# Scratch destinations of the Scalar engine's accumulating activations: output-weight row sums and second-layernorm squares

A Trainium2 kernel in raw Bass, reviewed for correctness before it was run.

## The reference

~~~python
import numpy as np
import jax
import jax.numpy as jnp
def _softmax(x, axis=-1):
    return jax.nn.softmax(x, axis=axis)
def _gelu(x):
    return jax.nn.gelu(x, approximate=True)
def _silu(x):
    return jax.nn.silu(x)
def _sigmoid(x):
    return jax.nn.sigmoid(x)
def _layernorm(x, axis=-1, eps=1e-05):
    m = jnp.mean(x, axis=axis, keepdims=True)
    v = jnp.var(x, axis=axis, keepdims=True)
    return (x - m) / jnp.sqrt(v + eps)
def _scatter_add(tgt, idx, src, axis=0):
    return tgt.at[idx].add(src)
def _segment_sum(src, seg, n):
    return jax.ops.segment_sum(src, seg, n)
kernel_name = 'mk_xattn_ffn_d1_seqx_r4_3e3110'
def setup_inputs(seed: int=0):
    np.random.seed(seed)
    _w = jnp.asarray
    def _rec_inputs():
        import jax
        import jax.numpy as jnp
        _rk = jax.random.key(seed)
        x = 7.22e-05 + 1 * jax.random.normal(jax.random.fold_in(_rk, 1), (1, 2048, 256), jnp.float32)
        _lenS = 2048 - jax.random.randint(jax.random.fold_in(_rk, 7), (1,), 0, max(1, 2048 // 4) + 1, jnp.int32)
        _lenS2 = 1601 - jax.random.randint(jax.random.fold_in(_rk, 8), (1,), 0, max(1, 1601 // 4) + 1, jnp.int32)
        _ctx_1024P = jax.random.normal(jax.random.fold_in(_rk, 11), (1, 16, 256), jnp.float32)
        _ctx_1024c = jax.random.dirichlet(jax.random.fold_in(_rk, 511), 0.3 * jnp.ones((16,), jnp.float32), (1, 1601))
        _ctx_1024t = jnp.einsum('bsk,bkd->bsd', _ctx_1024c, _ctx_1024P)
        _ctx_1024t = _ctx_1024t * jax.lax.rsqrt(jnp.mean(jnp.square(_ctx_1024t)) + 1e-12) * 0.953939
        ctx_1024 = 4.13588e-05 + 0.999923 * (_ctx_1024t + 0.3 * jax.random.normal(jax.random.fold_in(_rk, 611), (1, 1601, 256), jnp.float32))
        return (x, ctx_1024)
    x, ctx_1024 = _rec_inputs()
    def _L0_xattn_setup():
        import math
        import jax, jax.numpy as jnp
        import numpy as np
        H = 16
        D_MODEL = 256
        DK = D_MODEL // H
        K_FACTOR = 2
        def _time_delay_agg_inference(v, corr):
            B, _, _, L = v.shape
            top_k = min(int(K_FACTOR * math.log(L)), L)
            mean_value = jnp.mean(corr, axis=(1, 2))
            weights, delay = jax.lax.top_k(mean_value, top_k)
            tmp_corr = jax.nn.softmax(weights, axis=-1)
            idx = (delay[:, :, None] + jnp.arange(L)) % L
            gathered = jnp.take_along_axis(v[:, None], idx[:, :, None, None, :], axis=-1)
            return jnp.einsum('bk,bkhdl->bhdl', tmp_corr, gathered)
        key = jax.random.key(seed)
        ks = jax.random.split(key, 11)
        B, L, D = (4, 512, D_MODEL)
        s = 1.0 / math.sqrt(D)
        return {'queries': jax.random.normal(ks[0], (B, L, D), jnp.float32), 'keys': jax.random.normal(ks[1], (B, L, D), jnp.float32), 'values': jax.random.normal(ks[2], (B, L, D), jnp.float32), 'Wq': jax.random.normal(ks[3], (D, H * DK), jnp.float32) * s, 'bq': jnp.zeros((H * DK,), jnp.float32), 'Wk': jax.random.normal(ks[4], (D, H * DK), jnp.float32) * s, 'bk': jnp.zeros((H * DK,), jnp.float32), 'Wv': jax.random.normal(ks[5], (D, H * DK), jnp.float32) * s, 'bv': jnp.zeros((H * DK,), jnp.float32), 'Wo': jax.random.normal(ks[6], (H * DK, D), jnp.float32) * s, 'bo': jnp.zeros((D,), jnp.float32)}
    _L0_xattn_all = _L0_xattn_setup()
    _L0_xattn_in = {k: v for k, v in _L0_xattn_all.items() if k in ('Wq', 'bq', 'Wk', 'bk', 'Wv', 'bv', 'Wo', 'bo')}
    del _L0_xattn_all
    def _L0_ffn_setup():
        import jax, jax.numpy as jnp
        import numpy as np
        def _ste(w, w_q):
            return w + jax.lax.stop_gradient(w_q - w)
        def quantize_w8_per(w, axis):
            amax = jnp.clip(jnp.max(jnp.abs(w), axis=axis, keepdims=True), 1e-08, None)
            scale = 127.0 / amax
            w_q = jnp.clip(jnp.round(w * scale), -128.0, 127.0) / scale
            return _ste(w, w_q)
        def quantize_a16(x):
            amax = jnp.clip(jnp.max(jnp.abs(x)), 1e-08, None)
            scale = 32767.0 / amax
            x_q = jnp.clip(jnp.round(x * scale), -32768.0, 32767.0) / scale
            return _ste(x, x_q)
        key = jax.random.key(seed)
        k1, k2, k3 = jax.random.split(key, 3)
        d_model, d_ff = (256, 1024)
        x = jax.random.normal(k1, (4, 512, d_model), dtype=jnp.float32)
        W_in = jax.random.normal(k2, (d_model, d_ff), dtype=jnp.float32) / np.sqrt(d_model)
        b_in = jnp.zeros((d_ff,), dtype=jnp.float32)
        W_out = jax.random.normal(k3, (d_ff, d_model), dtype=jnp.float32) / np.sqrt(d_ff)
        b_out = jnp.zeros((d_model,), dtype=jnp.float32)
        return {'x': x, 'W_in': W_in, 'b_in': b_in, 'W_out': W_out, 'b_out': b_out}
    _L0_ffn_all = _L0_ffn_setup()
    _L0_ffn_in = {k: v for k, v in _L0_ffn_all.items() if k in ('W_in', 'b_in', 'W_out', 'b_out')}
    del _L0_ffn_all
    return {'x': x, 'ctx_1024': ctx_1024, 'L0_xattn_Wq': _L0_xattn_in['Wq'], 'L0_xattn_bq': _L0_xattn_in['bq'], 'L0_xattn_Wk': _L0_xattn_in['Wk'], 'L0_xattn_bk': _L0_xattn_in['bk'], 'L0_xattn_Wv': _L0_xattn_in['Wv'], 'L0_xattn_bv': _L0_xattn_in['bv'], 'L0_xattn_Wo': _L0_xattn_in['Wo'], 'L0_xattn_bo': _L0_xattn_in['bo'], 'L0_ffn_W_in': _L0_ffn_in['W_in'], 'L0_ffn_b_in': _L0_ffn_in['b_in'], 'L0_ffn_W_out': _L0_ffn_in['W_out'], 'L0_ffn_b_out': _L0_ffn_in['b_out']}
def reference(x, ctx_1024, L0_xattn_Wq, L0_xattn_bq, L0_xattn_Wk, L0_xattn_bk, L0_xattn_Wv, L0_xattn_bv, L0_xattn_Wo, L0_xattn_bo, L0_ffn_W_in, L0_ffn_b_in, L0_ffn_W_out, L0_ffn_b_out):
    import jax
    import jax.numpy as jnp
    def _L0_xattn_ref(queries, keys, values, Wq, bq, Wk, bk, Wv, bv, Wo, bo):
        import math
        import jax, jax.numpy as jnp
        import numpy as np
        H = 16
        D_MODEL = 256
        DK = D_MODEL // H
        K_FACTOR = 2
        def _time_delay_agg_inference(v, corr):
            B, _, _, L = v.shape
            top_k = min(int(K_FACTOR * math.log(L)), L)
            mean_value = jnp.mean(corr, axis=(1, 2))
            weights, delay = jax.lax.top_k(mean_value, top_k)
            tmp_corr = jax.nn.softmax(weights, axis=-1)
            idx = (delay[:, :, None] + jnp.arange(L)) % L
            gathered = jnp.take_along_axis(v[:, None], idx[:, :, None, None, :], axis=-1)
            return jnp.einsum('bk,bkhdl->bhdl', tmp_corr, gathered)
        B, Lq, _ = queries.shape
        Lk = keys.shape[1]
        q = (queries @ Wq + bq).reshape(B, Lq, H, DK)
        k = (keys @ Wk + bk).reshape(B, Lk, H, DK)
        v = (values @ Wv + bv).reshape(B, Lk, H, DK)
        if Lq > Lk:
            pad = ((0, 0), (0, Lq - Lk), (0, 0), (0, 0))
            k = jnp.pad(k, pad)
            v = jnp.pad(v, pad)
        else:
            k = k[:, :Lq]
            v = v[:, :Lq]
        qt = jnp.transpose(q, (0, 2, 3, 1))
        kt = jnp.transpose(k, (0, 2, 3, 1))
        vt = jnp.transpose(v, (0, 2, 3, 1))
        qf = jnp.fft.rfft(qt)
        kf = jnp.fft.rfft(kt)
        c = qf.real * kf.real + 1j * -(qf.imag * kf.imag)
        corr = jnp.fft.irfft(c, n=Lq).astype(qt.dtype)
        agg = _time_delay_agg_inference(vt, corr)
        out = jnp.transpose(agg, (0, 3, 1, 2)).reshape(B, Lq, H * DK)
        return out @ Wo + bo
    def _L0_ffn_ref(x, W_in, b_in, W_out, b_out):
        import jax, jax.numpy as jnp
        import numpy as np
        def _ste(w, w_q):
            return w + jax.lax.stop_gradient(w_q - w)
        def quantize_w8_per(w, axis):
            amax = jnp.clip(jnp.max(jnp.abs(w), axis=axis, keepdims=True), 1e-08, None)
            scale = 127.0 / amax
            w_q = jnp.clip(jnp.round(w * scale), -128.0, 127.0) / scale
            return _ste(w, w_q)
        def quantize_a16(x):
            amax = jnp.clip(jnp.max(jnp.abs(x)), 1e-08, None)
            scale = 32767.0 / amax
            x_q = jnp.clip(jnp.round(x * scale), -32768.0, 32767.0) / scale
            return _ste(x, x_q)
        W_in_sim = quantize_w8_per(W_in, axis=0)
        W_out_sim = quantize_w8_per(W_out, axis=1)
        x_sim = quantize_a16(x)
        hidden = jax.nn.gelu(x_sim @ W_in_sim + b_in, approximate=False)
        hidden_sim = quantize_a16(hidden)
        out = hidden_sim @ W_out_sim + b_out
        return out
    x = x + _L0_xattn_ref(_layernorm(x, axis=-1), ctx_1024, ctx_1024, L0_xattn_Wq, L0_xattn_bq, L0_xattn_Wk, L0_xattn_bk, L0_xattn_Wv, L0_xattn_bv, L0_xattn_Wo, L0_xattn_bo)
    x = x + _L0_ffn_ref(_layernorm(x, axis=-1), L0_ffn_W_in, L0_ffn_b_in, L0_ffn_W_out, L0_ffn_b_out)
    return x
_drawn_inputs = setup_inputs
def setup_inputs(seed=0):
    import zlib
    import numpy as np
    out = dict(_drawn_inputs(seed))
    spreads = {'L0_xattn_bq': (0.0, 0.1),
     'L0_xattn_bk': (0.0, 0.1),
     'L0_xattn_bv': (0.0, 0.1),
     'L0_xattn_bo': (0.0, 0.1),
     'L0_ffn_b_in': (0.0, 0.1),
     'L0_ffn_b_out': (0.0, 0.1)}
    factors = {}
    for name, (base, spread) in spreads.items():
        noise = np.random.default_rng([zlib.crc32(name.encode()), seed]).standard_normal(out[name].shape)
        drawn = base * np.exp(spread * noise) if base else spread * noise
        out[name] = jnp.asarray(drawn.astype(out[name].dtype))
    for name, factor in factors.items():
        out[name] = (out[name] * factor).astype(out[name].dtype)
    return out
~~~

## The kernel before

This version failed with a data race:

~~~text
RaceCondition: Single-core race (core 0)
WRITE(arena) without proper synchronization with prior op WRITE(arena) which is Activation instruction #30, but this WRITE is only synchronized with Activation instructions through #23.
Prior Instruction I-255 : ACT Activation wait:S[ld_wv]>=32 out=[dt.float32@arena_set+24576:[[36864, 128], [1, 256]], dt.float32@sm_set+11:[[795, 128], [1, 1]]] in=[dt.float32@arena_set+26112:[[36864, 128], [1, 256]], 0, 1, 0] func=ActivationFunctionType.Copy 
Current Instruction I-256 : ACT Activation out=[dt.float32@arena_set+24576:[[36864, 128], [1, 256]], dt.float32@sm_set+12:[[795, 128], [1, 1]]] in=[dt.float32@arena_set+26368:[[36864, 128], [1, 256]], 0, 1, 0] func=ActivationFunctionType.Copy  update:S[act_link]++1
~~~

Parts that the change does not touch are left out, as marked.

~~~python
import concourse.bass as bass
from concourse import mybir
from contextlib import ExitStack
import numpy as np
T = 2048
TC = 1601
D = 256
FF = 1024
NA, NB = 128, 16
NS, NG, NJ = 64, 16, 4
NM = 32
TOPK = int(2 * np.log(T))
AF = TC // NB
NC = 112
def shape_tables():
    a, b = np.arange(NA), np.arange(NB)
    F = np.zeros((NA, NS, 2))
    for s in range(NS):
        F[:, s, 0] = np.cos(2 * np.pi * ((s * a) % NA) / NA)
        F[:, s, 1] = -np.sin(2 * np.pi * ((s * a) % NA) / NA)
    F[:, 0, 1] = 1.0 - 2.0 * (a % 2)
    U = np.zeros((NS, NM, NB, 2))
    V = np.zeros((NS, NM, NB, 2))
    sign = np.ones((NS, NM))
    for s in range(NS):
        for m in range(NM):
            k, part = m // 2, m % 2
            if s:
                f, w = s + NA * k, 2
            elif k == 0:
                f, w, part, src = (T // 2) * part, 1, 0, 0
            elif k < 8:
                f, w, src = NA * k, 2, 0
            else:
                f, w, src = NA // 2 + NA * (k - 8), 2, 1
            th = 2 * np.pi * ((f * b) % T) / T
            c, n = np.cos(th), -np.sin(th)
            if s:
                U[s, m, :, 0], U[s, m, :, 1] = (c, -n) if part == 0 else (n, c)
            else:
                U[s, m, :, src] = c if part == 0 else n
            V[s, m] = U[s, m] * w / T
            if part:
                sign[s, m] = 1.0 if f > T // 2 else -1.0
    P = V * (sign / D)[:, :, None, None]
    UR, UI, W = np.zeros_like(U), np.zeros_like(U), np.zeros_like(V)
    for m in range(NM):
        UR[:, m], UI[:, m] = U[:, m - m % 2], U[:, m - m % 2 + 1]
        W[:, m] = -V[:, m + 1] if m % 2 == 0 else V[:, m - 1]
    UR[0, 1], UI[0, 0:2], W[0, 0:2] = U[0, 1], 0, 0
    rows = [AF + 1 if x < TC - AF * NB else AF for x in range(NB)]
    ind = np.stack([F[0:rows[x]].sum(0) for x in range(NB)], 1)
    def by_row(x):
        return x.reshape(NG, NJ, NM, 32).transpose(1, 2, 0, 3).reshape(128, -1)
    out = {
        "F": F.reshape(NA, 128),
        "IB": np.tile(np.concatenate([ind[:, 1].ravel(), ind[:, 0].ravel(), ind[0, :, :].ravel()])[None], (128, 1)),
        "UT": U.reshape(NG, NJ, NM, 32).transpose(1, 3, 0, 2).reshape(128, -1),
        "IND": ind.reshape(NG, 128).T,
        "U": by_row(U), "P": by_row(P),
        "FR": np.concatenate([F.reshape(NA, NG, NJ, 2).transpose(2, 1, 3, 0).reshape(NS, 256), np.zeros((64, 256))], 0),
        "FQ": np.concatenate([F.reshape(NA, NG, NJ, 2).transpose(2, 1, 3, 0).reshape(NJ, NG, 256), np.zeros((NJ, NG, 256))], 1).reshape(128, 256),
        "J": np.kron(np.eye(NJ), np.ones((NM, NG))),
        "JT": np.concatenate([np.kron(np.eye(NJ), np.ones((NG, NM))), np.zeros((64, 128))], 0),
        "G": np.concatenate([np.tile(np.eye(NG), (NJ, 1)), np.zeros((64, NG))], 0),
        "UR": by_row(UR), "UI": by_row(UI), "V": by_row(V), "W": by_row(W),
        "FT": F.transpose(1, 2, 0).reshape(128, NA),
        "I": np.eye(128),
        "L": np.triu(np.ones((128, 128)), 1),
        "DK": np.concatenate([np.kron(np.eye(NB), np.ones((1, NB))), np.zeros((112, 256))], 0),
        "FS": F.reshape(NA, NG, NJ, 2).transpose(0, 3, 2, 1).reshape(NA, 128),
    }
    at, pos = {}, 0
    for k, x in out.items():
        at[k] = (pos, pos + x.shape[1])
        pos += x.shape[1]
    return np.concatenate(list(out.values()), 1).astype(np.float32), at
def build(nc, x, ctx_in, wqT, wkT, wvT, wo, winT, wout, cols, rows, tab, out, at):
    f32, bf16, f16 = mybir.dt.float32, mybir.dt.bfloat16, mybir.dt.float16
    ALU, ACT, AX = mybir.AluOpType, mybir.ActivationFunctionType, mybir.AxisListType
    MAGIC = 12582912.0
    TAKEN = -3.3e38
    NCONST = tab.shape[1]
    es = ExitStack()
    with es:
        SL = 4096
        arena = es.enter_context(nc.sbuf_tensor("arena", [128, 9 * SL], f32))
        def slot(n, cols=SL, skip=0):
            return arena[:, n * SL + skip:n * SL + skip + cols]
        xs = slot(0)
        cx = slot(1)
        xh = slot(2)
        DW = D + 1
        vh = arena[:, 2 * SL:2 * SL + NG * DW]
        vmo = slot(4, 512).rearrange("p (g c) -> p g c", g=NG)
        dg = slot(3, 2048, 2048).rearrange("p (b c) -> p b c", b=NB)
        xt = slot(3)
        BU = slot(4, 2048).rearrange("p (g c) -> p g c", g=NG)
        NM_ = slot(4, 2048, 2048).rearrange("p (g c) -> p g c", g=NG)
        BUT = slot(6, 2048).rearrange("p (g c) -> p g c", g=NG)
        MIX = slot(6, 2048, 2048).rearrange("p (g c) -> p g c", g=NG)
        ct = slot(5)
        steps = slot(4, 2048, 2048)
        junk = slot(6, 256)
        qt = slot(7)
        wraw = slot(8)
        H = arena[:, 1 * SL:5 * SL].rearrange("p (f t) -> p f t", f=8)
        Hhi = arena[:, 6 * SL:8 * SL].bitcast(f16).rearrange("p (f t) -> p f t", f=8)
        Hlo5 = slot(5).bitcast(f16).rearrange("p (f t) -> p f t", f=4)
        Hlo8 = slot(8).bitcast(f16).rearrange("p (f t) -> p f t", f=4)
        yhi = slot(5, 2048).bitcast(bf16).rearrange("p (h t) -> p h t", h=2)
        ylo = slot(5, 2048, 2048).bitcast(bf16).rearrange("p (h t) -> p h t", h=2)
        def sb(name, shape, dt=f32):
            return es.enter_context(nc.sbuf_tensor(name, shape, dt))
        tabs = sb("tabs", [128, NCONST])
        def tb(name, p=128):
            return tabs[0:p, at[name][0]:at[name][1]]
        def tb3(name):
            return tb(name).rearrange("p (g c) -> p g c", g=NG)
        wqT_s, wkT_s, wvT_s, wo_s = (slot(6, 512, 512 * i).rearrange("p (h n) -> p h n", h=2) for i in range(4))
        wqk, wvo = sb("wqk", [128, 2, D]), sb("wvo", [128, 2, DW])
        wox = slot(6, 2 * DW, 2560).rearrange("p (h n) -> p h n", h=2)
        dcr = sb("dcr", [128, 2, 32])
        qrow = sb("qrow", [1, 32])
        bvo = sb("bvo", [128, DW])
        um = sb("um", [128, NM])
        bvb = slot(6, 256, 2304).rearrange("p (h n) -> p h n", h=2)
        winq = sb("winq", [128, 2, FF], bf16)
        woutq = sb("woutq", [128, 8, D], f16)
        colv = sb("colv", [128, 16])
        rowv = sb("rowv", [128, D])
        scr = sb("scr", [128, 4, 1024])
        scr16 = scr[:].rearrange("p n c -> p (n c)").bitcast(mybir.dt.int16)\
                      .rearrange("p (n c two) -> p n c two", n=4, two=2)[:, :, :, 0]
        winq_t = wraw[:, 0:1024].bitcast(bf16).rearrange("p (f d) -> p f d", f=8)
        wtmp = scr[:, 3, 0:2 * D].rearrange("p (n c) -> p n c", n=2)
        gram = scr[:, 0, 0:512].rearrange("p (g c) -> p g c", g=NG)
        pr1 = scr[:, 0, 512:1024].rearrange("p (g c) -> p g c", g=NG)
        pr2 = scr[:, 1, 0:512].rearrange("p (g c) -> p g c", g=NG)
        own = scr[0:NS, 1, 512:1024]
        ins = sb("ins", [NS, NM])
        sm = sb("sm", [128, 795])
        sq = [0]
        def small(n, p=128):
            sq[0] += n
            return sm[0:p, sq[0] - n:sq[0]]
        eps, one, posM, negM, mhalf, ve = *(small(1) for _ in range(5)), small(4)
        wqb = small(2)
        ws, wm2, nmb, boc = small(2), small(2), small(1), small(2)
        mv2 = small(32).rearrange("p (b k) -> p b k", b=NB)
        axm, mm, m2 = small(16), small(16), small(16)
        st = small(96).rearrange("p (b k) -> p b k", b=NB)
        mv = small(32).rearrange("p (b k) -> p b k", b=NB)
        sd, rs, nt, nmr = small(16), small(16), small(16), small(16)
        warm = small(2)
        ab, mean, ex, wn, eq, pre, gone = (small(16) for _ in range(7))
        negmx, zr, rz, eqrow, neq = (small(1) for _ in range(5))
        m16 = small(16, NB)
        v16, exv, eqv = small(16), small(16), small(16)
        cand = scr[0:NB, 2, 0:256]
        left = scr[0:NB, 2, 256:256 + 128]
        left2 = scr[:, 2, 512:512 + 256]
        r1, r2 = small(16), small(16)
        wx, wm, wom = small(8), small(8), small(8)
        rf, hrf, wg, rwg = small(8), small(8), small(1), small(1)
        ss1, ss2 = small(8), small(8)
        ym, hm, am, yb, hb = small(16), small(17), small(1), small(1), small(1)
        ysc, hsc, sc1, sc2 = small(1), small(1), small(8), small(1)
        a1, a2, a3 = small(1, 1), small(1, 1), small(1, 1)
        ones = sb("ones", [128, 128])
        inv = sb("inv", [1, 128])
        identb = sb("identb", [128, 128], bf16)
        ps = es.enter_context(nc.psum_tensor("ps", [128, 8, 512], f32))
        def sem(name):
            return es.enter_context(nc.semaphore(name))
        names = ("ld_F ld_ib ld_wqk ld_tab ld_wv ld_win ld_wout ld_col ld_row "
                 "pe dve_link act_link pool_const bu_ready z_a z_d bt_zero x2b_ready nz_ready "
                 "xh_a xh_d steps_1 steps_ready dc_zero qt_ready wqk_ready wqb_ready dc_ready wvo_ready bvo_ready bvb_ready gram_a gram_d ab_ready own_ready "
                 "ss1_ready ss2_ready wt_ready woutq_ready mean_ready cand_ready v16_ready ex_ready eq_ready wn_ready "
                 "w1_ready vh_ready mix_ready bt_ready w2_ready nm_ready os_a os_d tr_a x2_ready sd_ready wox_ready boc_ready vmo_zero vmo_ready um_ready mm_ready m2_ready xc_ready var_d var_a dg_p dg_d "
                 "var_ready rs_ready yt_ready am_ready a1_ready ysc_ready winq_ready "
                 "wom_ready wg_ready rf_ready yu_ready yhi_ready yq_ready h_ready hm_ready ha_ready hsc_ready "
                 "yq_scale hhi_first hu_a hu_d hu_p nm_a nm_c hhi_ready hq_ready o_ready out_done ct_ready ones_ready rs2_ready pool_chain xt_a xt_d identb_ready").split()
        S = {n: sem(n) for n in names}
        ld_ctx = [sem(f"ld_ctx{i}") for i in range(4)]
        ld_half = [sem(f"ld_half{i}") for i in range(2)]
        ld_xs = [sem(f"ld_x{i}") for i in range(4)]
        order = []
        order += [("HT", 0)] + [("CD", i) for i in range(8)] + [("GG", 0), ("SM", 0)]
        order += [("QP", i) for i in range(8)] + [("XD", i) for i in range(8)]
        order += [("GR", i) for i in range(4)] + [("UU", 0), ("WVO", 0), ("WVO", 1), ("IN", 0), ("BVO", 0)]
        order += [("ME", 0), ("TM", 0), ("VP", 0), ("VP", 1), ("BC", 0), ("VP", 2), ("VP", 3), ("EQ", 0), ("VP", 4), ("VP", 5)]
        order += [("WB", 0), ("WB", 1), ("W1", 0), ("W2", 0)] + [("VP", i) for i in range(6, 12)]
        order += [("MX", 0), ("MX", 1)] + [("VP", i) for i in range(12, 16)]
        order += [("OO", i) for i in range(4)] + [("MX", 2), ("MX", 3)]
        order += [("OO", i) for i in range(4, 8)] + [("TR", 0), ("TR", 1)]
        for i in range(6):
            order += [("IV", i), ("TR", i + 2)]
        order += [("IV", 6), ("IV", 7), ("UM", 0)]
        for i in range(0, 8, 2):
            order += [("TY", i), ("TY", i + 1)] + ([("MM", 0)] if i == 0 else []) + [("HT", 1 + i // 2)]
        order += [("AM1", 0), ("AM2", 0), ("HT", 5)]
        order += [("M1", i) for i in range(8)] + [("WG1", 0)] + [("M1", i) for i in range(8, 16)] + [("WG2", 0)]
        order += [("M1", i) for i in range(16, 32)] + [("HT", 6), ("HM1", 0), ("HM2", 0), ("HT", 7)]
# ... lines 205 to 242 left out
        ACT_SQUARES = (3, 3, 2, 2)
        DVE_ROUNDS = (0, 1, 3, 7, 11)
        POOL_ROUNDS = (5, 9, 13)
# ... lines 246 to 265 left out
        def _(sp):
# ... lines 267 to 274 left out
            sp.dma_start(tb("IB"), tab[:, at["IB"][0]:at["IB"][1]]).then_inc(S["ld_ib"], 16)
            x3 = x[0].rearrange("(a b) d -> a (b d)", b=NB)
            for i in range(4):
                sp.dma_start(xs[:, 1024 * i:1024 * i + 1024], x3[:, 1024 * i:1024 * i + 1024]).then_inc(ld_xs[i], 16)
            sp.dma_start(wvT_s, wvT.rearrange("(h p) n -> p h n", p=128)).then_inc(S["ld_wv"], 16)
            sp.dma_start(wo_s, wo.rearrange("(h p) n -> p h n", p=128)).then_inc(S["ld_wv"], 16)
            sp.dma_start(tabs[:, at["UT"][0]:NCONST], tab[:, at["UT"][0]:NCONST]).then_inc(S["ld_tab"], 16)
            sp.dma_start(rowv[:], rows[0:1, :].to_broadcast([128, D])).then_inc(S["ld_row"], 16)
# ... lines 283 to 300 left out
        def _(pool):
# ... lines 302 to 311 left out
            g.memset(posM, MAGIC)
            g.memset(negM, -MAGIC)
            g.memset(eps, 1e-5)
            g.memset(mhalf, -0.5)
            g.memset(dcr[:], 0.0)
            g.memset(qrow[:], 0.0).then_inc(S["dc_zero"], 1)
            g.memset(BU, 0.0).then_inc(S["pool_const"], 1)
            pool.wait_ge(S["ld_ib"], 16)
            s4 = steps.rearrange("p (s b r) -> p b s r", b=NB, r=2)
            g.tensor_copy(s4[:, 1:NB], tb("IB")[:, 0:128].rearrange("p (s r) -> p s r", r=2).unsqueeze(1).to_broadcast([128, NB - 1, NS, 2]))\
             .then_inc(S["steps_1"], 1)
            g.tensor_copy(s4[:, 0], tb("IB")[:, 128:256].rearrange("p (s r) -> p s r", r=2)).then_inc(S["steps_ready"], 1)
            pool.wait_ge(S["ld_tab"], 16)
            g.tensor_copy(identb[:], tb("I")).then_inc(S["identb_ready"], 1)
            pool.wait_ge(S["identb_ready"], 1)
            pool.wait_ge(S["qt_ready"], 8)
            g.memset(NM_, 0.0).then_inc(S["nz_ready"], 1)
            x3 = xs.rearrange("p (b d) -> p b d", b=NB)
            pool.wait_ge(S["xh_a"], 4)
            pool.wait_ge(S["xh_d"], 2)
            for b in range(NB):
                g.tensor_scalar(x3[:, b, :], x3[:, b, :], mv[:, b, 0:1], None, ALU.subtract).then_inc(S["xc_ready"], 1)
            pool.wait_ge(S["xc_ready"], NB)
            pool.wait_ge(S["ab_ready"], 1)
            g.memset(vmo, 0.0).then_inc(S["vmo_zero"], 1)
            pool.wait_ge(S["vmo_zero"], 1)
            filled(pool, "BVO", 0)
            g.memset(BUT, 0.0).then_inc(S["bt_zero"], 1)
            pool.wait_ge(S["bt_zero"], 1)
            pool.wait_ge(S["vh_ready"], NG)
            g.tensor_copy(arena[:, 4 * SL:4 * SL + 16 * 33:33], vh[:, D::DW]).then_inc(S["vmo_ready"], 1)
            for k in range(3):
                q = slice(4 * k, 4 * k + 4)
                pool.wait_ge(S["var_a"], sum(ACT_SQUARES[:k + 1]))
                pool.wait_ge(S["var_d"], k + 1)
                chain(g.tensor_scalar(ve, mv2[:, q, 1], 1e-5, None, ALU.add))
                chain(g.tensor_tensor(rs[:, q], ve, mhalf.to_broadcast([128, 4]), ALU.pow))
                chain(g.tensor_tensor(nt[:, q], rs[:, q], rs[:, q], ALU.mult))
                chain(g.tensor_tensor(nt[:, q], nt[:, q], ve, ALU.mult))
                chain(g.tensor_scalar(nt[:, q], nt[:, q], -0.5, 1.5, ALU.mult, ALU.add))
                g.tensor_tensor(rs[:, q], rs[:, q], nt[:, q], ALU.mult).then_inc(S["rs2_ready"], 1)
                pool.wait_ge(S["rs2_ready"], k + 1)
                for b in range(4 * k, 4 * k + 4):
                    g.tensor_scalar(dg[:, b, :], tb("I"), rs[:, b:b + 1], None, ALU.mult).then_inc(S["dg_p"], 1)
            pool.wait_ge(S["mm_ready"], 1)
            chain(g.tensor_tensor(m2, mm, mv[:, :, 0], ALU.add))
            g.tensor_scalar(m2, m2, nmb, None, ALU.subtract).then_inc(S["m2_ready"], 1)
            pool.wait_ge(S["m2_ready"], 1)
            pool.wait_ge(S["ld_row"], 16)
            pool.wait_ge(S["yq_ready"], 4)
            chain(g.tensor_tensor(x3, x3, m2.unsqueeze(2).to_broadcast([128, NB, D]), ALU.add))
            g.tensor_tensor(x3, x3, rowv[:].unsqueeze(1).to_broadcast([128, NB, D]), ALU.add).then_inc(S["x2b_ready"], 1)
            pool.wait_ge(S["hsc_ready"], 1)
            for n in POOL_ROUNDS:
                pool.wait_ge(S["hq_ready"], n - 3)
                g.tensor_scalar(scr[:, n % 4, :], piece(H, n), hsc, MAGIC, ALU.mult, ALU.add).then_inc(S["hu_p"], 1)
        def spectrum(h, q):
            return cx[:, h * 2048:(h + 1) * 2048].rearrange("p (b s r) -> p b s r", b=NB, r=2)[:, :, 16 * q:16 * q + 16]
        def constant_bin(h):
            return cx[:, h * 2048:(h + 1) * 2048:128]
        def spread(buf, h, bq):
            v = buf[:, h * 2048:(h + 1) * 2048].rearrange("p (s b r) -> p b s r", b=NB, r=2)
            return v[:, 4 * bq:4 * bq + 4]
        @block.scalar
        def _(act):
            a = nc.scalar
            linked = [0]
            def link(ins_):
                linked[0] += 1
                ins_.then_inc(S["act_link"], 1)
                act.wait_ge(S["act_link"], linked[0])
            act.dma_start(colv[:], cols).then_inc(S["ld_col"], 16)
            act.wait_ge(S["pool_const"], 1)
            a.activation(warm[:, 0:1], one, ACT.Sqrt)
            for i in range(8):
                filled(act, "CD", i)
                a.copy(spread(ct, i % 2, i // 2), bank("CD", i).rearrange("p (b s r) -> p b s r", b=4, r=2)).then_inc(S["ct_ready"], 1)
            x3 = xs.rearrange("p (b d) -> p b d", b=NB)
            xh3 = xh.rearrange("p (b d) -> p b d", b=NB)
            filled(act, "GG", 0)
            a.copy(wqk[:].rearrange("p h n -> p (h n)"), bank("GG", 0)).then_inc(S["wqk_ready"], 1)
            filled(act, "SM", 0)
            sm_ = bank("SM", 0)
            a.copy(wqb, sm_[:, 0:2]).then_inc(S["wqb_ready"], 1)
            act.wait_ge(S["dc_zero"], 1)
            for k in range(2):
                a.mul(dcr[:, k, 0:32:2], sm_[:, 2 + k:3 + k].to_broadcast([128, NB]), float(NA))
            a.mul(qrow[0:1, 0:32:2], sm_[0:1, 4:5].to_broadcast([1, NB]), float(NA)).then_inc(S["dc_ready"], 1)
            def normalise_x(k):
                act.wait_ge(S["var_ready"], k + 1)
                a.activation(sd[:, 8 * k:8 * k + 8], mv[:, 8 * k:8 * k + 8, 1], ACT.Sqrt, bias=eps).then_inc(S["sd_ready"], 1)
                act.wait_ge(S["rs_ready"], k + 1)
                for b in range(8 * k, 8 * k + 6):
                    ins_ = a.activation(xh3[:, b, :], x3[:, b, :], ACT.Identity, bias=nmr[:, b:b + 1], scale=rs[:, b:b + 1])
                    if b % 8 in (3, 5):
                        ins_.then_inc(S["xh_a"], 1)
            normalise_x(0)
            normalise_x(1)
            act.wait_ge(S["ld_wv"], 32)
            for k in range(2):
                ins_ = a.activation(junk, wo_s[:, k, :], ACT.Copy, accum_out=ws[:, k:k + 1])
            link(ins_)
            link(a.mul(wm2, ws, -1.0 / D))
            for k in range(2):
                a.activation(wox[:, k, 0:D], wo_s[:, k, :], ACT.Identity, bias=wm2[:, k:k + 1])
            a.mul(wox[:, :, D], ws, 1.0 / D).then_inc(S["wox_ready"], 1)
            for i in range(0, 8, 2):
                filled(act, "XD", i)
                a.copy(spread(xt, 0, i // 2), bank("XD", i).rearrange("p (b s r) -> p b s r", b=4, r=2)).then_inc(S["xt_a"], 1)
            act.wait_ge(S["ld_tab"], 16)
            for j in range(NJ):
                q = slice(32 * j, 32 * j + 32)
                a.copy(BU[q, :, q], tb3("UT")[q]).then_inc(S["bu_ready"], 1)
            win3 = wraw[:, 0:2048].rearrange("p (f d) -> p f d", f=8)
            wou3 = wraw[:, 2048:4096].rearrange("p (f d) -> p f d", f=8)
            def quantise(w3, scales, to, f):
                for k in range(2):
                    ins_ = a.activation(wtmp[:, k], w3[:, f + k, :], ACT.Identity, bias=posM, scale=scales[:, f + k:f + k + 1])
                link(ins_)
                for k in range(2):
                    ins_ = a.activation(to[:, f + k, :], wtmp[:, k], ACT.Identity, bias=negM)
                link(ins_)
                return ins_
            act.wait_ge(S["ss1_ready"], 1)
            quantise(win3, ss1, winq_t, 0)
            for i in range(4):
                filled(act, "GR", i)
                for j in (0, 1):
                    q = slice(32 * j, 32 * j + 32)
                    ins_ = a.copy(gram[q, 4 * i:4 * i + 4, :],
                                  bank("GR", i).rearrange("p (g c) -> p g c", g=4)[q, :, q])
                ins_.then_inc(S["gram_a"], 1)
                if i < 2:
                    quantise(win3, ss1, winq_t, 2 * i + 2)
            quantise(win3, ss1, winq_t, 6)
            a.copy(warm[:, 1:2], one).then_inc(S["wt_ready"], 1)
            for h in range(2):
                filled(act, "WVO", h)
                a.copy(wvo[:, h, :], bank("WVO", h)[:, 0:DW]).then_inc(S["wvo_ready"], 1)
            filled(act, "BVO", 0)
            a.copy(bvo[:], bank("BVO", 0)[:, 0:DW]).then_inc(S["bvo_ready"], 1)
            link(a.activation(warm, bank("BVO", 0)[:, DW:DW + 2], ACT.Copy, scale=-1.0 / D, accum_out=nmb))
            a.activation(boc, colv[:, 14:16], ACT.Identity, bias=nmb).then_inc(S["boc_ready"], 1)
            act.wait_ge(S["ss2_ready"], 1)
            for f in range(0, 4, 2):
                quantise(wou3, ss2, woutq, f)
            act.wait_ge(S["bt_zero"], 1)
            for j in range(NJ):
                q = slice(32 * j, 32 * j + 32)
                a.copy(BUT[q, :, q], tb3("U")[q]).then_inc(S["bt_ready"], 1)
            a.activation(warm[:, 0:1], one, ACT.Exp)
            act.wait_ge(S["v16_ready"], 1)
            link(a.mul(negmx, v16[:, 0:1], -1.0))
            a.activation(exv[:, 0:TOPK], v16[:, 0:TOPK], ACT.Exp, bias=negmx, accum_out=zr)
            a.activation(ex, mean, ACT.Exp, bias=negmx).then_inc(S["ex_ready"], 1)
            for f in range(4, 8, 2):
                quantise(wou3, ss2, woutq, f)
            a.copy(warm[:, 1:2], one).then_inc(S["woutq_ready"], 1)
            for i in range(2):
                filled(act, "WB", i)
                a.copy(winq[:, i, :], bank("WB", i).bitcast(bf16)).then_inc(S["winq_ready"], 1)
            def mixed(*units):
                for i in units:
                    filled(act, "MX", i)
                    a.copy(MIX[:, 4 * i:4 * i + 4, :].rearrange("p g c -> p (g c)"), bank("MX", i)).then_inc(S["mix_ready"], 1)
            def place(h):
                act.wait_ge(S["nm_c"], h + 1)
                gs = slice(8 * h, 8 * h + 8)
                for j in (0, 1):
                    q = slice(32 * j, 32 * j + 32)
                    ins_ = a.copy(NM_[q, gs, q], pr1[q, gs])
                ins_.then_inc(S["nm_a"], 1)
            place(0)
            mixed(0, 1)
            place(1)
            for i in range(0, 8, 2):
                if i == 4:
                    mixed(2, 3)
                filled(act, "OO", i)
                ins_ = a.copy(spectrum(0, i // 2), bank("OO", i).rearrange("p (s b r) -> p b s r", b=NB, r=2))
                if i == 0:
                    ins_.then_inc(S["z_a"], 1)
                    act.wait_ge(S["z_a"], 1)
                    ins_ = a.activation(constant_bin(0), constant_bin(0), ACT.Identity, bias=boc[:, 0:1])
                ins_.then_inc(S["os_a"], 1)
            a.activation(warm[:, 0:1], one, ACT.Sqrt)
            def transposed(k):
                for i in (2 * k, 2 * k + 1):
                    filled(act, "TY", i)
                    a.copy(qt.rearrange("p (h t) -> p h t", h=2)[:, :, 256 * i:256 * i + 256],
                           bank("TY", i).rearrange("p (h t) -> p h t", h=2)).then_inc(S["yt_ready"], 1)
            def turned(i):
                filled(act, "TR", i)
                a.copy(ct[:, 512 * i:512 * i + 512], bank("TR", i)).then_inc(S["tr_a"], 1)
            def squares(k):
                for b in range(4 * k, 4 * k + ACT_SQUARES[k]):
                    act.wait_ge(S["x2_ready"], b // 2 + 1)
                    a.activation(junk, x3[:, b, :], ACT.Square, scale=1.0 / 16, accum_out=mv2[:, b, 1:2]).then_inc(S["var_a"], 1)
            for i in range(4):
                turned(i)
            squares(0)
            turned(4)
            turned(5)
            turned(6)
            squares(1)
            turned(7)
            filled(act, "UM", 0)
            a.copy(um[:], bank("UM", 0)[:, 0:NM]).then_inc(S["um_ready"], 1)
            squares(2)
            transposed(0)
            squares(3)
            act.wait_ge(S["var_a"], sum(ACT_SQUARES))
            act.wait_ge(S["var_d"], 4)
            a.activation(sd[:, 12:16], mv2[:, 12:16, 1], ACT.Sqrt, bias=eps).then_inc(S["sd_ready"], 1)
            filled(act, "MM", 0)
            a.copy(mm, bank("MM", 0)[:, 0:NB]).then_inc(S["mm_ready"], 1)
            a.activation(warm[:, 1:2], one, ACT.Gelu)
            transposed(1)
            transposed(2)
            transposed(3)
            act.wait_ge(S["yq_scale"], 1)
            act.wait_ge(S["yt_ready"], 8)
            yt3 = qt.rearrange("p (h t) -> p h t", h=2)
            for h in range(2):
                a.mul(yhi[:, h, 0:512], yt3[:, h, 0:512], ysc).then_inc(S["yhi_ready"], 1)
            for c in range(1, 4):
                a.mul(yhi[:, :, 512 * c:512 * c + 512], yt3[:, :, 512 * c:512 * c + 512], ysc)\
                 .then_inc(S["yhi_ready"], 1)
            act.wait_ge(S["ysc_ready"], 1)
            for n in range(32):
                c, f = n // 8, n % 8
                filled(act, "M1", n)
                a.activation(H[:, f, 512 * c:512 * c + 512], bank("M1", n), ACT.Gelu,
                             bias=colv[:, 6 + f:7 + f], scale=sc1[:, f:f + 1]).then_inc(S["h_ready"], 1)
            act.wait_ge(S["hsc_ready"], 1)
            def rounded(n):
                if n >= 4:
                    act.wait_ge(S["hq_ready"], n - 3)
                a.activation(scr[:, n % 4, :], piece(H, n),
                             ACT.Identity, bias=posM, scale=hsc).then_inc(S["hu_a"], 1)
            def high(n):
                if n == 0:
                    a.mul(piece(Hhi, 0)[:, 0:512], piece(H, 0)[:, 0:512], hrf[:, 0:1]).then_inc(S["hhi_first"], 1)
                    a.mul(piece(Hhi, 0)[:, 512:1024], piece(H, 0)[:, 512:1024], hrf[:, 0:1]).then_inc(S["hhi_ready"], 1)
                    return
                a.mul(piece(Hhi, n), piece(H, n), hrf[:, n % 8:n % 8 + 1]).then_inc(S["hhi_ready"], 1)
            for n in range(16):
                high(n)
                if n < 15 and n + 1 not in DVE_ROUNDS + POOL_ROUNDS:
                    rounded(n + 1)
        @block.vector
        def _(dve):
            v = nc.vector
            linked = [0]
            def link(ins_):
                linked[0] += 1
                ins_.then_inc(S["dve_link"], 1)
                dve.wait_ge(S["dve_link"], linked[0])
            x3 = xs.rearrange("p (b d) -> p b d", b=NB)
            xh3 = xh.rearrange("p (b d) -> p b d", b=NB)
            def vproj(*units):
                for i in units:
                    filled(dve, "VP", i)
                    v.scalar_tensor_tensor(out=vh[:, DW * i:DW * i + DW], in0=bvo[:], scalar=tb("IND")[:, i:i + 1],
                                           in1=bank("VP", i)[:, 0:DW], op0=ALU.mult, op1=ALU.add).then_inc(S["vh_ready"], 1)
            def spread_bins(dst, src):
                return v.tensor_tensor(dst.rearrange("s (g b r) -> s g b r", g=NG, r=2),
                                       src[0:NS, 0:NM].rearrange("s (r b) -> s b r", r=2).unsqueeze(1).to_broadcast([NS, NG, NB, 2]),
                                       tb("G", NS).unsqueeze(2).unsqueeze(3).to_broadcast([NS, NG, NB, 2]), ALU.mult)
            def normalise_x(k):
                dve.wait_ge(S["sd_ready"], k + 1)
                reciprocal_root(v, 8 * k, 8 * k + 8, link, v.reciprocal(rs[:, 8 * k:8 * k + 8], sd[:, 8 * k:8 * k + 8])).then_inc(S["rs_ready"], 1)
                for b in range(8 * k + 6, 8 * k + 8):
                    ins_ = v.tensor_scalar(xh3[:, b, :], x3[:, b, :], mv[:, b, 0:1], rs[:, b:b + 1], ALU.subtract, ALU.mult)
                ins_.then_inc(S["xh_d"], 1)
            dve.wait_ge(S["ld_col"], 16)
            v.tensor_copy(bvb, colv[:, 4:6].unsqueeze(2).to_broadcast([128, 2, 128])).then_inc(S["bvb_ready"], 1)
            def statistics_x(i):
                dve.wait_ge(ld_xs[i], 16)
                for b in range(4 * i, 4 * i + 4):
                    ins_ = v.bn_stats(st[:, b, :], x3[:, b, :])
                if i % 2:
                    link(ins_)
                    for b in range(4 * i - 4, 4 * i + 4):
                        ins_ = v.bn_aggr(mv[:, b, :], st[:, b, :])
                    ins_.then_inc(S["var_ready"], 1)
            def projected(i):
                h, c = i // 4, i % 4
                filled(dve, "QP", i)
                v.scalar_tensor_tensor(out=qt[:, h * 2048 + c * 512:h * 2048 + c * 512 + 512], in0=steps[:, 512 * c:512 * c + 512],
                                       scalar=wqb[:, h:h + 1], in1=bank("QP", i), op0=ALU.mult, op1=ALU.add).then_inc(S["qt_ready"], 1)
            statistics_x(0)
            statistics_x(1)
            dve.wait_ge(S["wqb_ready"], 1)
            dve.wait_ge(S["steps_1"], 1)
            dve.wait_ge(S["steps_ready"], 1)
            projected(0)
            dve.wait_ge(S["var_ready"], 1)
# ... lines 610 to 715 left out
            def statistics(k):
# ... lines 717 to 722 left out
                for b in own_:
                    ins_ = v.bn_stats(st[:, b, :], x3[:, b, :])
                link(ins_)
                for b in own_:
                    ins_ = v.bn_aggr(mv2[:, b, :], st[:, b, :])
                ins_.then_inc(S["var_d"], 1)
            def largest(k):
                return v.tensor_reduce(axm[:, 4 * k:4 * k + 4], x3[:, 4 * k:4 * k + 4, :], AX.X, ALU.max, apply_absolute_value=True)
            dve.wait_ge(S["xc_ready"], NB)
            statistics(0)
# ... lines 733 to 740 left out
            link(v.reciprocal(r, sd[:, 12:16]))
            link(v.scalar_tensor_tensor(out=n_, in0=mv2[:, 12:16, 1], scalar=1e-5, in1=r, op0=ALU.add, op1=ALU.mult))
            link(v.scalar_tensor_tensor(out=n_, in0=n_, scalar=-0.5, in1=r, op0=ALU.mult, op1=ALU.mult))
            v.scalar_tensor_tensor(out=r, in0=n_, scalar=1.5, in1=r, op0=ALU.add, op1=ALU.mult).then_inc(S["rs_ready"], 1)
# ... lines 745 to 826 left out
        def _(pe):
            t = nc.tensor
            F = tb("F")
# ... lines 830 to 1123 left out
def kernel(x, ctx_1024, L0_xattn_Wq, L0_xattn_bq, L0_xattn_Wk, L0_xattn_bk, L0_xattn_Wv, L0_xattn_bv,
# ... lines 1125 to 1141 left out
    aps = {k: nc.dram_tensor(k + "_dram", v.shape, mybir.dt.from_np(v.dtype), kind="ExternalInput").ap()
           for k, v in arrays.items()}
    out = nc.dram_tensor("out_dram", (1, T, D), mybir.dt.float32, kind="ExternalOutput").ap()
# ... lines 1145 to 1148 left out
~~~

## The change

The Scalar engine computes row sums of Wo and sums of squares of the mean-free residual through `accum_out`; the elementwise results are thrown away. The change gives each of these activations its own scratch area, so that no two of them write the same bytes and none has to wait for the one before. The Wo sums go to two 256-column fp32 pieces in an unused part of slot 6. The squares go to sixteen bf16 rows laid over the dead `BUT` half of that slot.

~~~diff
--- before.py
+++ after.py
@@ -100,9 +100,9 @@
         BUT = slot(6, 2048).rearrange("p (g c) -> p g c", g=NG)
         MIX = slot(6, 2048, 2048).rearrange("p (g c) -> p g c", g=NG)
         ct = slot(5)
         steps = slot(4, 2048, 2048)
-        junk = slot(6, 256)
+        junk = slot(6, 2048).bitcast(bf16).rearrange("p (b c) -> p b c", b=NB)
         qt = slot(7)
         wraw = slot(8)
         H = arena[:, 1 * SL:5 * SL].rearrange("p (f t) -> p f t", f=8)
         Hhi = arena[:, 6 * SL:8 * SL].bitcast(f16).rearrange("p (f t) -> p f t", f=8)
@@ -408,9 +408,9 @@
             normalise_x(0)
             normalise_x(1)
             act.wait_ge(S["ld_wv"], 32)
             for k in range(2):
-                ins_ = a.activation(junk, wo_s[:, k, :], ACT.Copy, accum_out=ws[:, k:k + 1])
+                ins_ = a.activation(slot(6, 256, 3328 + 256 * k), wo_s[:, k, :], ACT.Copy, accum_out=ws[:, k:k + 1])
             link(ins_)
             link(a.mul(wm2, ws, -1.0 / D))
             for k in range(2):
                 a.activation(wox[:, k, 0:D], wo_s[:, k, :], ACT.Identity, bias=wm2[:, k:k + 1])
@@ -505,9 +505,9 @@
                 a.copy(ct[:, 512 * i:512 * i + 512], bank("TR", i)).then_inc(S["tr_a"], 1)
             def squares(k):
                 for b in range(4 * k, 4 * k + ACT_SQUARES[k]):
                     act.wait_ge(S["x2_ready"], b // 2 + 1)
-                    a.activation(junk, x3[:, b, :], ACT.Square, scale=1.0 / 16, accum_out=mv2[:, b, 1:2]).then_inc(S["var_a"], 1)
+                    a.activation(junk[:, b, :], x3[:, b, :], ACT.Square, scale=1.0 / 16, accum_out=mv2[:, b, 1:2]).then_inc(S["var_a"], 1)
             for i in range(4):
                 turned(i)
             squares(0)
             turned(4)
~~~

## The check

The check is the build for the chip, then a run in the instruction-level simulator with its race detector on. The run must end, and the outputs must be finite and agree with the reference within bounds. The ways it can end:

A. it passes
B. a data race: two accesses to the same memory (SBUF, PSUM or DRAM) that nothing orders, a PSUM bank conflict among them
C. a semaphore race: a wait that different increments can meet, or an increment or clear that is not ordered with a wait and can change what the wait sees
D. deadlock or hang: instructions wait on each other for ever, whether the build finds the cycle, the simulator stops, or the run times out
E. NaN or inf turns up in an output or on the way
F. wrong values: finite, but they differ from the reference by more than the check allows
G. a read of memory that was never written or still holds another tile's data, or an access out of bounds
H. the build refuses the kernel: no space, an operand or instruction that the hardware rules do not allow, or a check of the builder such as low-precision accumulation
I. the chip stops the program with an error

## The review, before the run

**The reported race.** The two Wo passes now write `slot(6, 256, 3328 + 256 * k)`, which is columns 3328–3583 and 3584–3839. The other early tenants of slot 6 are the four weights (0–2047), `bvb` (2304–2559) and `wox` (2560–3073), so nothing overlaps. `link(ins_)` on the second pass covers both passes before `wm2` reads `ws`. The later tenant of these columns is `MIX` (2048–4095, units 2 and 3), written by the same engine after many links. Safe.

**The squares.** `junk[:, b, :]` is 256 bf16, or 128 words, at column 128·b. The rows used are b = 0–2, 4–6, 8, 9, 12 and 13, so the highest column is 1791 and all rows are disjoint.
- The area is `BUT`. Its visible life is the Pool memset, four ACT copies and, by its role, the MX products.
- ACT has passed `filled(act, "MX", i)` for all four units and later TR units before `squares(0)`, so those accesses are ordered transitively.
- UM appears to need `MIX` and `vmo`, which are outside columns 0–2047.
- `Hhi` later covers slot 6. `act.wait_ge(S["var_a"], sum(ACT_SQUARES))` waits for all 10 squares first.

**Types and numerics.** `bf16` is defined before use, and 4096 bf16 split as 16×256 is exact. The accumulator target `mv2` stays fp32. By the Trainium skill's "ScalarE activation tables" page, the accumulator adds fp32 results, so rounding the discarded output costs nothing. Even rounded addends would move the variance by only about 1e-4.

**Counts.** `var_a` gets 3+3+2+2 = 10. Pool waits for 3, 6 and 8, and ACT waits for 10. `squares(0)` needs `x2_ready` 2 (IV 1) after TR 3, and `squares(1)` needs 4 (IV 3) after TR 6. `squares(3)` needs 7 (IV 6), which comes before TY in PE order. `xh_a` reaches 4 and `xc_ready` reaches 16. No cycle is visible.

**Other writes of the same kind.** The earlier report shows that the detector wants a semaphore between two overlapping ACT writes even in program order. A remaining throwaway destination is `warm`, two columns.
- `a.copy(warm[:, 1:2], one).then_inc(S["wt_ready"], 1)` writes column 1 and is not linked.
- Two `wvo` copies and the `bvo` copy follow, none with a wait on ACT's own progress.
- `link(a.activation(warm, bank("BVO", 0)[:, DW:DW + 2], ... accum_out=nmb))` then writes columns 0 and 1. Its link comes after the write and orders only later work.

The last ACT instruction known complete through `act_link` is the end of `quantise(win3, ss1, winq_t, 6)`, one instruction before that copy. The waits in between are `filled` on WVO 0, WVO 1 and BVO, so the copy is covered only if PE waited on `wt_ready` or `wvo_ready`, directly or through another engine, before finishing BVO.

By their roles, `wt_ready` serves WB and `wvo_ready` serves VP, and both come after BVO in `order`. BVO itself needs `bvb`, `wox`, `ones` and `colv`. If banks rotate by eight, BVO takes over the bank of GR 0, whose release is also older than the copy. The PE block is not shown, so this is not certain, but nothing visible orders the two writes of `warm[:, 1]`. The first run stopped before reaching this point, so it did not clear it.

The other `warm` writes are separated by links, by `z_a` or by later waits.

**Second doubt.** The same activation reads the BVO bank after the `bvo` copy has already raised `bvo_ready`. If the bank is released on `bvo_ready` rather than `boc_ready`, PE could overwrite it during that read.

**Least trust:** the `warm` destination of the `nmb` activation, against the unlinked `wt_ready` copy.

Chances: A 0.28, B 0.59, C 0.02, D 0.03, E 0.01, F 0.04, G 0.01, H 0.02, I 0.00.

Forecast: B

## The result

The version failed with a data race.

~~~text
RaceCondition: Single-core race (core 0)
WRITE(sm) without proper synchronization with prior op WRITE(sm) which is Activation instruction #68, but this WRITE is only synchronized with Activation instructions through #67.
Prior Instruction I-313 : ACT TensorCopy wait:S[act_link]>=10 out=[dt.float32@sm_set+291:[[795, 128], [1, 1]]] in=[dt.float32@sm_set+1:[[795, 128], [1, 1]]]  update:S[wt_ready]++1
Current Instruction I-320 : ACT Activation out=[dt.float32@sm_set+290:[[795, 128], [1, 2]], dt.float32@sm_set+15:[[795, 128], [1, 1]]] in=[dt.float32@ps_set+1793:[[4096, 128], [1, 2]], 0, -0.00390625, 0] func=ActivationFunctionType.Copy  update:S[act_link]++1
~~~

## The repair

A later version passed the same check. Against the failing version:

~~~diff
--- before.py
+++ after.py
@@ -133,26 +133,26 @@
         scr16 = scr[:].rearrange("p n c -> p (n c)").bitcast(mybir.dt.int16)\
                       .rearrange("p (n c two) -> p n c two", n=4, two=2)[:, :, :, 0]
         winq_t = wraw[:, 0:1024].bitcast(bf16).rearrange("p (f d) -> p f d", f=8)
         wtmp = scr[:, 3, 0:2 * D].rearrange("p (n c) -> p n c", n=2)
         gram = scr[:, 0, 0:512].rearrange("p (g c) -> p g c", g=NG)
         pr1 = scr[:, 0, 512:1024].rearrange("p (g c) -> p g c", g=NG)
         pr2 = scr[:, 1, 0:512].rearrange("p (g c) -> p g c", g=NG)
         own = scr[0:NS, 1, 512:1024]
         ins = sb("ins", [NS, NM])
-        sm = sb("sm", [128, 795])
+        sm = sb("sm", [128, 797])
         sq = [0]
         def small(n, p=128):
             sq[0] += n
             return sm[0:p, sq[0] - n:sq[0]]
         eps, one, posM, negM, mhalf, ve = *(small(1) for _ in range(5)), small(4)
         wqb = small(2)
-        ws, wm2, nmb, boc = small(2), small(2), small(1), small(2)
+        ws, wm2, nmb, boc, bos = small(2), small(2), small(1), small(2), small(2)
         mv2 = small(32).rearrange("p (b k) -> p b k", b=NB)
         axm, mm, m2 = small(16), small(16), small(16)
         st = small(96).rearrange("p (b k) -> p b k", b=NB)
         mv = small(32).rearrange("p (b k) -> p b k", b=NB)
         sd, rs, nt, nmr = small(16), small(16), small(16), small(16)
         warm = small(2)
         ab, mean, ex, wn, eq, pre, gone = (small(16) for _ in range(7))
         negmx, zr, rz, eqrow, neq = (small(1) for _ in range(5))
         m16 = small(16, NB)
@@ -444,19 +444,19 @@
                 if i < 2:
                     quantise(win3, ss1, winq_t, 2 * i + 2)
             quantise(win3, ss1, winq_t, 6)
             a.copy(warm[:, 1:2], one).then_inc(S["wt_ready"], 1)
             for h in range(2):
                 filled(act, "WVO", h)
                 a.copy(wvo[:, h, :], bank("WVO", h)[:, 0:DW]).then_inc(S["wvo_ready"], 1)
             filled(act, "BVO", 0)
             a.copy(bvo[:], bank("BVO", 0)[:, 0:DW]).then_inc(S["bvo_ready"], 1)
-            link(a.activation(warm, bank("BVO", 0)[:, DW:DW + 2], ACT.Copy, scale=-1.0 / D, accum_out=nmb))
+            link(a.activation(bos, bank("BVO", 0)[:, DW:DW + 2], ACT.Copy, scale=-1.0 / D, accum_out=nmb))
             a.activation(boc, colv[:, 14:16], ACT.Identity, bias=nmb).then_inc(S["boc_ready"], 1)
             act.wait_ge(S["ss2_ready"], 1)
             for f in range(0, 4, 2):
                 quantise(wou3, ss2, woutq, f)
             act.wait_ge(S["bt_zero"], 1)
             for j in range(NJ):
                 q = slice(32 * j, 32 * j + 32)
                 a.copy(BUT[q, :, q], tb3("U")[q]).then_inc(S["bt_ready"], 1)
             a.activation(warm[:, 0:1], one, ACT.Exp)
~~~

## Which parts matter

Each of these was run through the same check:

- only the part of the repair at lines 142 to 142 (from `sm = sb("sm", [128, 795])`) of the failing version: failed with a data race, as before
- only the part of the repair at lines 149 to 149 (from `ws, wm2, nmb, boc = small(2), small(2), small(1), small(2)`) of the failing version: failed with a data race, as before
- the repair without its part at lines 142 to 142 (from `sm = sb("sm", [128, 795])`) of the failing version: passed the check
- the repair without its part at lines 453 to 453 (from `link(a.activation(warm, bank("BVO", 0)[:, DW:DW + 2], ACT.Copy, scale=`) of the failing version: failed with a data race, as before

## Why

**The fault.** Two Scalar engine instructions write the same column of scratch with nothing between them that proves the first complete:

- `a.copy(warm[:, 1:2], one).then_inc(S["wt_ready"], 1)`
- `link(a.activation(warm, bank("BVO", 0)[:, DW:DW + 2], ACT.Copy, scale=-1.0 / D, accum_out=nmb))`

Counting the `small(...)` calls puts `nmb` at column 15 of `sm` and `warm` at columns 290 and 291. The tool's prior instruction writes `sm_set+291`. The current one writes two columns from `sm_set+290`, and its accumulator goes to `sm_set+15`. They overlap in one column, `warm[:, 1]`.

**Why only through #67.** Up to the copy, ACT has linked twice for the Wo sums and twice in each of four `quantise(win3, ...)` calls: 2 + 8 = 10. The message shows `wait:S[act_link]>=10` on the copy itself. That wait proves the last quantise instruction, #67, complete. The copy is #68.

The copy increments `wt_ready`, but no ACT wait on that semaphore is visible. Then come two `wvo` copies and the `bvo` copy, with only `filled` waits on the PE between them. The tool's count shows that none of those waits carried #68 back to ACT. The `link` around the `nmb` activation acts after that write, so it cannot order it against earlier ones.

**Relation to the change.** None of the changed lines is at fault. These two lines are the same in the version before, whose run stopped earlier, at the overlapping `junk` writes (I-255 and I-256). The new scratch for the Wo sums removed that report, and the next race of the same kind became the first. The new rows for the squares are kept in the version that passed.

**The repair.** Two parts do the work together. Line 453 sends the discarded output to `bos`, and line 149 declares `bos`. Without line 453 the race stays; line 149 alone leaves it too. Together, without line 142, they pass. Line 453 alone would name an undeclared `bos` (not run).

This is a cure: the two instructions no longer share a byte, so there is nothing left to order between them. No wait is added and no work is delayed.

Line 142, `sm` from 795 to 797 columns, has nothing to do with it. Alone it fails as before, and without it the repair passes. The visible `small` calls use 613 columns, so two more fit.

Waiting on `wt_ready` in ACT before the `nmb` activation should also order the two writes (not run).

**Not settled.** Which engine waits on `wt_ready`, and what releases the BVO bank, stand in lines left out. The address `ps_set+1793` places the read in bank 3, column 257, which is `DW`. The repaired version still reads the bank after `bvo_ready` is raised and passes, so the detector accepts that read.

## On a chip

Probably only the checker objects. In the visible code nothing reads `warm`; it only takes thrown-away results, and `nmb` goes to its own column, so either order of the two writes would leave the outputs the same. This rests on the code; no chip run is shown.

## The review in hindsight

The review was right in both letter and place. The deciding step was to take the earlier report as a rule about overlapping ACT writes in program order and then look for a remaining throwaway destination, here `warm`.

It then found the last instruction known complete: "the end of `quantise(win3, ss1, winq_t, 6)`, one instruction before that copy". The tool's "#68" and "through #67" say exactly that. It also noted that the link on the `nmb` activation "comes after the write and orders only later work".

It left open whether the PE's waits could cover the copy, since that block is left out, and its guess that they do not was confirmed. Its second doubt, the BVO bank read after `bvo_ready`, was not borne out: the repaired version keeps that read and passes.

## What to carry to other kernels

When a race report on a scratch destination is fixed, list every other throwaway output on that engine, because the run stops at the first race and says nothing of later ones. For each pair of overlapping writes, find the last instruction whose completion a wait proves before the second write; program order on one engine did not satisfy the detector here. A wait placed after an instruction orders later work, not that instruction against earlier ones. Giving each discarded result its own bytes removes the overlap between those writes; the earlier and later users of the new bytes still have to be checked.
